# A change to a kernel

A Trainium2 kernel in raw Bass. Each change is traced through the code before it is run; then its result is given, and at the end why.

## The inputs

From the reference program:

~~~python
kernel_name = 'mk_seq_postln_d2_jaxref_r8_4bf7a7'
~~~

The reference program's inputs, by name, type and shape:

~~~text
L0_attn_x: float32 [4, 512, 128]
L0_attn_wq: float32 [1024, 128]
L0_attn_w_kv_down: float32 [64, 128]
L0_attn_w_k_up: float32 [1024, 64]
L0_attn_w_v_up: float32 [1024, 64]
L0_attn_wo: float32 [128, 1024]
L0_ffn_keys: float32 [16, 128]
L0_ffn_w1: float32 [16, 512, 128]
L0_ffn_b1: float32 [16, 512]
L0_ffn_w2: float32 [16, 128, 512]
L0_ffn_b2: float32 [16, 128]
L0_ffn_rw: float32 [16, 128]
L0_ffn_rb: float32 [16]
L1_attn_Wq: float32 [128, 128]
L1_attn_Wk: float32 [128, 128]
L1_attn_Wv: float32 [128, 128]
L1_ffn_wqkv: float32 [2, 128, 1536]
L1_ffn_q_scale: float32 [2, 64]
L1_ffn_k_scale: float32 [2, 64]
L1_ffn_wo: float32 [2, 512, 128]
L1_ffn_ln_g: float32 [2, 128]
L1_ffn_ln_b: float32 [2, 128]
L1_ffn_w1: float32 [2, 128, 682]
L1_ffn_b1: float32 [2, 682]
L1_ffn_w2: float32 [2, 341, 128]
L1_ffn_b2: float32 [2, 128]
~~~

## The kernel

This version passes the check below. Parts that the changes do not touch are left out, as marked.

~~~python
from contextlib import ExitStack
import numpy as np
import concourse.bass as bass
from concourse import mybir
ALU = mybir.AluOpType
ACT = mybir.ActivationFunctionType
AX = mybir.AxisListType
F32 = mybir.dt.float32
BF16 = mybir.dt.bfloat16
F32R = mybir.dt.float32r
P = 128
NB = 4
S = 512
D = 128
TPB = S // P
NT = NB * TPB
EPS = 1e-5
# ... lines 18 to 22 left out
NE = 16
FF = 512
FB = FF // P
TOPK = 4
NH1 = 16
HD1 = 8
QUADS = NH1 // 4
# ... lines 30 to 38 left out
class Preloaded:
    def __init__(self, nc, ctx, io):
        self.loads = []
        def tile(name, shape, dt=F32):
            return ctx.enter_context(nc.sbuf_tensor("pre_" + name, shape, dt))
        def load(dst, src):
            self.loads.append((dst, src))
        self.w1 = tile("w1", [P, 2, FF + FB])
# ... lines 47 to 52 stand in the diff
        load(self.w2[:, :, :, :], io["w2T"][:, 0:2 * FB, :].rearrange("p (e f) d -> p e f d", e=2))
        self.wq, self.wk = (tile(n, [P, QUADS * P]) for n in ("wq", "wk"))
        self.wv = tile("wv", [P, P])
        self.rot = tile("rot", [P, 4 * NB])
        self.identb = tile("identb", [P, P], BF16)
        for dst, src in ((self.wq, "c_wqT"), (self.wk, "c_wkT"), (self.wv, "c_wvT"), (self.rot, "c_rot"),
                         (self.identb, "identb")):
            load(dst[:, :], io[src])
# ... lines 61 to 84 left out
class Norm:
    def __init__(self, nc, ctx, keep, ps, banks, ready, counts, prefix):
        def sb(name, shape):
            return ctx.enter_context(nc.sbuf_tensor(prefix + name, shape, F32))
        def sem(name):
            return nc.alloc_semaphore(prefix + name)
        self.nc, self.keep, self.ps, self.banks, self.ready, self.counts = nc, keep, ps, banks, ready, counts
        self.stats = sb("stats", [P, NT, 6])
        self.mv = sb("mv", [P, NT, 2])
        self.var = sb("var", [P, NT])
        self.rstd = sb("rstd", [P, NT])
        self.eps = sb("eps", [P, TPB])
        self.neg_half = sb("neg_half", [P, TPB])
        self.consts = sem("consts")
        self.stats_done = sem("stats_done")
        self.mv_done = sem("mv_done")
        self.var_done = sem("var_done")
        self.rstd_done = sem("rstd_done")
        self.norm_done = sem("norm_done")
        self.turn_mm = sem("turn_mm")
        self.turn_ev = sem("turn_ev")
    def pool(self, pool):
        nc = self.nc
        nc.gpsimd.memset(self.eps[:, :], EPS).then_inc(self.consts, 1)
        nc.gpsimd.memset(self.neg_half[:, :], -0.5).then_inc(self.consts, 1)
# ... lines 110 to 118 left out
    def vector(self, dve):
        nc, x = self.nc, self.keep["x"]
        def moments(b):
            dve.wait_ge(self.ready, self.counts[b])
            for t in range(b * TPB, (b + 1) * TPB):
                nc.vector.bn_stats(self.stats[:, t, :], x[:, t, :]).then_inc(self.stats_done, 1)
            dve.wait_ge(self.stats_done, TPB * (b + 1))
            for t in range(b * TPB, (b + 1) * TPB):
                ins = nc.vector.bn_aggr(self.mv[:, t, :], self.stats[:, t, :])
            ins.then_inc(self.mv_done, 1)
        def normalise(b):
            dve.wait_ge(self.rstd_done, b + 1)
            for t in range(b * TPB, (b + 1) * TPB):
                ins = nc.vector.tensor_scalar(x[:, t, :], x[:, t, :], self.mv[:, t, 0:1], self.rstd[:, t:t + 1],
                                              ALU.subtract, ALU.mult)
            ins.then_inc(self.norm_done, 1)
# ... lines 135 to 139 left out
    def tensor(self, pe):
        for b in range(NB):
            pe.wait_ge(self.norm_done, b + 1)
            for t in range(TPB):
                ins = self.nc.tensor.transpose(self.ps[:, self.banks[b], t * P:(t + 1) * P],
                                               self.keep["x"][:, b * TPB + t, :], self.keep["ident"][:, :])
            ins.then_inc(self.turn_mm, 1)
    def scalar(self, act):
        for b in range(NB):
            act.wait_ge(self.turn_mm, b + 1)
            self.nc.scalar.activation(self.keep["xT"][:, b, :], self.ps[:, self.banks[b], :],
                                      ACT.Copy).then_inc(self.turn_ev, 1)
def wait_past(eng, sem, count):
    if not isinstance(count, int) or count > 0:
        eng.wait_ge(sem, count)
def attention0(nc, ctx, io, keep):
    def sb(name, shape, dt=F32):
        return ctx.enter_context(nc.sbuf_tensor("a_" + name, shape, dt))
    def sem(name):
        return nc.alloc_semaphore("a_" + name)
    ps = keep["ps"]
# ... lines 161 to 178 left out
    qkT = sb("qkT", [P, 2, 2, S])
    negmax = sb("negmax", [P, NU])
    den = sb("den", [P, 2, NU])
    rden = sb("rden", [P, NU])
    rden_x = sb("rden_x", [P, S])
    prob = sb("prob", [P, 4, S])
# ... lines 185 to 196 stand in the diff
    o_ld = sem("o_ld")
    pre_ld = sem("pre_ld")
    set_mm = sem("set_mm")
# ... lines 200 to 206 stand in the diff
    rope_mul = sem("rope_mul")
    rope_add = sem("rope_add")
    qkT_mm = sem("qkT_mm")
# ... lines 210 to 217 left out
    recip = sem("recip")
    r_wide = sem("r_wide")
    r_mm = sem("r_mm")
# ... lines 221 to 233 stand in the diff
            step(b, b, False)
        with eng.Fori(1, NP0 - 1) as h:
            for b in range(NB):
                step(h * NB + b, b, False)
        for b in range(NB):
            step(NI - NB + b, b, b == NB - 1)
    def later(n):
        return not isinstance(n, int) or n > 0
# ... lines 242 to 246 left out
    def _(sp):
        def load(dst, src):
            sp.dma_start(dst, src).then_inc(w_ld, 16)
        def load_later(dst, src):
            sp.dma_start(dst, src).then_inc(o_ld, 16)
        load(wd[:, :], io["wd"])
        load(wkT[:, :], io["wkT"])
        load(wqk[:, :, 0:P], io["wqT"].rearrange("c (h n) -> c h n", h=NP0))
        load(xT, io["xT"].rearrange("c (b n) -> c b n", b=NB))
        load(wdT[:, :], io["wdT"])
        load(cos[:, :, :], io["cos0"].rearrange("(t p) d -> p t d", p=P))
        load(sin[:, :, :], io["sin0"].rearrange("(t p) d -> p t d", p=P))
        load(cmask[:, :], io["cmask"])
        load(identb[:, :], io["identb"])
        load(ident[:, :], io["ident"])
# ... lines 262 to 270 stand in the diff
    @block.gpsimd
    def _(pool):
        nc.gpsimd.memset(ones[:, :], 1.0).then_inc(ones_set, 1)
        def rope_sum(n, w):
            pool.wait_ge(rope_mul, 2 * n + w + 1)
            wait_past(pool, qkT_mm, 2 * n + w - 1)
            nc.gpsimd.tensor_tensor(qk_r[:, w, :, :], qk_c[:, w, :, :], qk_s[:, w, :, :], ALU.add
                                    ).then_inc(rope_add, 1)
        def widen(n):
            pool.wait_ge(recip, n + 1)
            wait_past(pool, r_mm, n)
            nc.gpsimd.tensor_tensor(rden_x[:, :].rearrange("p (u d) -> p u d", u=NU),
                                    rden[:, :, None].broadcast_to([P, NU, LAT]),
                                    ones[:, None, 0:LAT].broadcast_to([P, NU, LAT]), ALU.mult).then_inc(r_wide, 1)
        rope_sum(0, 0)
        rope_sum(0, 1)
        pool.wait_ge(ones_set, 1)
        def step(n, b, final):
            if not final:
                rope_sum(n + 1, 0)
            if later(n):
                widen(n - 1)
            if not final:
# ... lines 294 to 300 stand in the diff
        nc.scalar.activation(wqk[:, :, P:2 * P], ps[:, 0:2, :].rearrange("p a (h n) -> p (a h) n", n=P),
                             ACT.Copy).then_inc(set_ev, 1)
        act.wait_ge(lat_mm, 1)
        nc.scalar.activation(lat[:, :, :], ps[:, 4:6, :].rearrange("p a (t l) -> p (a t) l", l=LAT), ACT.Copy
                             ).then_inc(lat_ev, 1)
        def copy_qkT(n, b, w):
            act.wait_ge(qkT_mm, 2 * n + w + 1)
            nc.scalar.activation(qkT[:, b % 2, w, :], qk_ps, ACT.Copy).then_inc(qkT_ev, 1)
        def exp(n, b, p, j):
# ... lines 310 to 313 left out
            nc.scalar.activation(prob[:, u % 4, 0:width(p)], score_ps(b, p, j)[:, 0:width(p)], ACT.Exp,
                                 bias=negmax[:, u:u + 1],
                                 accum_out=den[:, b % 2, 2 * i + j:2 * i + j + 1]).then_inc(exp_done, 1)
        def copy_pT(n, p):
            act.wait_ge(pT_mm, NU * n + 2 * p + 2)
            nc.scalar.activation(probT[:, 1, 0:width(p)], ps[:, 5, 0:width(p)], ACT.Copy).then_inc(pT_ev[1], 1)
        def copy_o(n):
            act.wait_ge(o_mm, n + 1)
            wait_past(act, o_norm, n)
            nc.scalar.activation(o_sb[:, :], o_ps, ACT.Copy).then_inc(o_ev, 1)
        copy_qkT(0, 0, 0)
        copy_qkT(0, 0, 1)
        act.wait_ge(set_mm, 2)
        nc.scalar.activation(wvo[:, :, :], ps[:, 6:8, :].rearrange("p a (h n) -> p (a h) n", n=P),
                             ACT.Copy).then_inc(set_ev, 1)
        def step(n, b, final):
# ... lines 330 to 345 left out
            if not final:
                copy_qkT(n + 1, b + 1, 1)
            copy_pT(n, 2)
# ... lines 349 to 355 stand in the diff
        nc.vector.tensor_scalar(wqk[:, :, 0:P], wqk[:, :, 0:P], SCALE, None, ALU.mult).then_inc(wq_scaled, 1)
        def rope(n, w):
            h = HD0 // 2
# ... lines 359 to 361 left out
            nc.vector.tensor_tensor(qk_c[:, w, :, :].rearrange("p t (g d) -> p t g d", d=HD0), src,
                                    cos[:, :, None, :].broadcast_to([P, TPB, 2, HD0]), ALU.mult)
# ... lines 364 to 377 left out
        def reciprocal(n, b):
            dve.wait_ge(exp_done, NU * (n + 1))
            wait_past(dve, r_wide, n)
            nc.vector.reciprocal(rden[:, :], den[:, b % 2, :]).then_inc(recip, 1)
        def normalise(n):
            dve.wait_ge(r_mm, n + 1)
            dve.wait_ge(o_ev, n + 1)
            wait_past(dve, y_mm, n)
            nc.vector.tensor_tensor(oT[:, :], m_ps, o_sb[:, :], ALU.mult).then_inc(o_norm, 1)
        def add_y(n, b):
            dve.wait_ge(y_mm, n + 1)
            wait_past(dve, y_add, n - NB + 1)
            ts = slice(b * TPB, (b + 1) * TPB)
            nc.vector.tensor_tensor(x[:, ts, :], m_ps.rearrange("p (t d) -> p t d", d=D), x[:, ts, :],
# ... lines 392 to 398 stand in the diff
            rowmax(n, b, 0, 1)
            if later(n):
                copy_pT(n - 1, 3)
# ... lines 402 to 419 left out
                add_y(n - 1, before)
        each(dve, step)
        copy_pT(NI - 1, 3)
# ... lines 423 to 436 stand in the diff
        for a in range(2):
            ins = nc.tensor.matmul(ps[:, a, :], wd[:, :], wkT[:, a * 512:(a + 1) * 512], start=True, stop=True)
        ins.then_inc(set_mm, 1)
        for n in range(NT):
            ins = nc.tensor.matmul(ps[:, 4 + n // 8, (n % 8) * LAT:(n % 8 + 1) * LAT],
                                   xT[:, n // TPB, (n % TPB) * P:(n % TPB + 1) * P], wdT[:, :], start=True, stop=True)
# ... lines 443 to 499 left out
        def spread(n):
            pe.wait_ge(r_wide, n + 1)
            wait_past(pe, y_add, n)
# ... lines 503 to 511 left out
                                       start=True, stop=True)
            ins.then_inc(y_mm, 1)
        for w in range(2):
# ... lines 515 to 521 stand in the diff
                ins = nc.tensor.matmul(ps[r, 6 + h // 4, (h % 4) * P:(h % 4 + 1) * P], wv[r, h, :], woT[r, h, :],
                                       start=True, stop=True)
        ins.then_inc(set_mm, 1)
        pe.wait_ge(lat_ev, 1)
        def step(n, b, final):
# ... lines 527 to 554 left out
        each(pe, step)
        values(NI - 1, NB - 1, 2)
        turn_p(NI - 1, 3)
# ... lines 558 to 576 stand in the diff
    def sem(name):
        return nc.alloc_semaphore("m_" + name)
# ... lines 579 to 590 stand in the diff
    tops = sb("tops", [P, NT, TOPK])
    tope = sb("tope", [P, NT, TOPK])
    topz = sb("topz", [P, NT])
    topr = sb("topr", [P, NT])
    topw = sb("topw", [P, NT, TOPK])
    hit = sb("hit", [P, NT, TOPK, NE])
    hitw = sb("hitw", [P, NT, TOPK, NE])
    gates = sb("gates", [P, NT, NE])
# ... lines 599 to 615 stand in the diff
    b2_mm = sem("b2_mm")
    b2_add = sem("b2_add")
    w_split = sem("w_split")
    held = sem("held")
    x_high = sem("x_high")
    x_low = sem("x_low")
    high_done = sem("high_done")
    low_done = sem("low_done")
    up_mm = sem("up_mm")
# ... lines 625 to 633 stand in the diff
            sp.dma_start(gate_all[:, k, :], gates_d[bass.ds(e, 1), :].broadcast_to([P, NB * S])).then_inc(g_ld[k], 16)
        sp.wait_ge(gT_ev, NB)
        sp.dma_start(gates_d, gatesT[:, :]).then_inc(g_st, 16)
# ... lines 637 to 639 left out
        with sp.Fori(1, NE // 2) as pair:
            for k in range(2):
                e = pair * 2 + k
                sp.wait_ge(gelu_done, FB * NB * (e - 1))
                sp.sem_inc(held, 1)
                sp.wait_ge(w_split, 4 * (e - 1))
                sp.sem_inc(held, 1)
                sp.dma_start(w1[:, k, :], io["w1T"][:, bass.ds(e, 1), :].rearrange("d a f -> d (a f)")
                             ).then_inc(w1_ld[k], 16)
                sp.dma_start(w2[:, k, :, :], io["w2T"][:, bass.ds(e * FB, FB), :]).then_inc(w2_ld[k], 16)
                sp.wait_ge(acc_done, NB * (e - 1) + NB)
                sp.sem_inc(held, 1)
# ... lines 652 to 658 stand in the diff
            nc.gpsimd.tensor_copy(w1p[:, k, 0, :], w1[:, k, 0:FF]).then_inc(w_split, 1)
# ... lines 660 to 665 stand in the diff
            nc.gpsimd.tensor_copy(w2p[:, k, 0, :, :], w2[:, k, :, :]).then_inc(w_split, 1)
# ... lines 667 to 685 stand in the diff
                nc.scalar.activation(hidp[:, c % 2, 0, f, :], hid[:, c % 2, f, :], ACT.Copy).then_inc(high_done, 1)
            for f in range(FB):
                act.wait_ge(up_mm, n * FB + f + 1)
                act.wait_ge(low_done, n * FB + f + 1)
                nc.scalar.activation(hid[:, c % 2, f, :], ps[:, f, :], ACT.Gelu, bias=w1[:, k, FF + f:FF + f + 1]
                                     ).then_inc(gelu_done, 1)
# ... lines 692 to 822 stand in the diff
    def sem(name):
        return nc.alloc_semaphore("c_" + name)
    ps = keep["ps"]
    m_ps = ps[:, 7, :]
    o_ps = ps[:, 6, :]
    shT_ps = m_ps.bitcast(BF16)[:, 0:S]
    pre = keep["pre"]
# ... lines 830 to 842 left out
    x, xT, ident = keep["x"], keep["xT"], keep["ident"]
    v1_zero = sem("v1_zero")
    shp_zero = sem("shp_zero")
    ones_set = sem("ones_set")
# ... lines 847 to 870 left out
    norm = Norm(nc, ctx, keep, ps, [0, 1, 2, 3], x_add, [QUADS * (b + 1) for b in range(NB)], "cn_")
# ... lines 872 to 876 left out
    def pair(turn):
        return slice(2 * (turn % 3), 2 * (turn % 3) + 2)
    def wait_pair(pe, turn):
        if turn < 3:
            return
        last = turn - 3
# ... lines 883 to 890 left out
    def split(k):
        return k // NUNIT, k % NUNIT // 2, 2 * (k % 2)
    @block.gpsimd
    def _(pool):
# ... lines 895 to 908 left out
        def add(m):
# ... lines 910 to 984 left out
    def _(dve):
# ... lines 986 to 1011 left out
        def normalise(m):
            dve.wait_ge(oT_mm, m + 1)
            if m:
                dve.wait_ge(x_add, m)
            o4 = m_ps.rearrange("p (t g c) -> p t g c", t=TPB, g=4)
            nc.vector.reciprocal(rcp[:, :, :], o4[:, :, :, HD1]).then_inc(rcp_done, 1)
            dve.wait_ge(rcp_done, m + 1)
            nc.vector.tensor_tensor(att[:, :, :, :], o4[:, :, :, 0:HD1],
                                    rcp[:, :, :, None].broadcast_to([P, TPB, 4, HD1]), ALU.mult
                                    ).then_inc(att_done, 1)
# ... lines 1022 to 1189 left out
def local_attention(nc, ctx, io, keep, layer):
# ... lines 1191 to 1194 left out
    def sb(name, shape, dt=F32):
        return ctx.enter_context(nc.sbuf_tensor(f"l{layer}_sb_" + name, shape, dt))
    def sem(name):
        return nc.alloc_semaphore(f"l{layer}_" + name)
    ps = keep["ps"]
# ... lines 1200 to 1204 left out
    pre = keep["pre"]
# ... lines 1206 to 1213 left out
    neg_half = sb("neg_half", [P, 2 * NH2])
# ... lines 1215 to 1228 left out
    ones = sb("ones", [P, HD2])
    o_sb = sb("o_sb", [P, INNER])
    oT = sb("oT", [P, INNER])
    x, ident = keep["x"], keep["ident"]
# ... lines 1233 to 1262 left out
    y_add = sem("y_add")
# ... lines 1264 to 1314 left out
        def step(n, t):
            norms(n + 1, (t + 1) % TPB)
            widen(n)
            rope_s(n + 2, (t + 2) % TPB)
        each_tile(pool, step)
    @block.scalar
    def _(act):
# ... lines 1322 to 1345 left out
        def exps(n, t, k):
# ... lines 1347 to 1351 left out
            for i in range(2):
                u = head(k, i)
                ins = nc.scalar.activation(prob[:, k % 2, i, WIN + c.start:2 * P],
                                           ps[:, 2 + k % 2, i * KEYS + c.start:(i + 1) * KEYS], ACT.Exp,
                                           bias=negmax[:, u:u + 1], scale=rn[:, t, u:u + 1], accum_out=den[:, t % 2, u:u + 1])
# ... lines 1357 to 1374 left out
        def step(n, t):
            exps(n, t, 0)
            exps(n, t, 1)
            if not first(n):
                copy_o(n - 1)
            copy_pT(n, t, 1)
            copy_qk(n + 2)
            exps(n, t, 2)
            exps(n, t, 3)
            copy_qT(n + 1, (t + 1) % TPB)
            copy_pT(n, t, 3)
            copy_kT(n + 1, (t + 1) % TPB)
            squares(n + 2)
            copy_v(n + 2, (t + 2) % TPB)
# ... lines 1389 to 1391 left out
    def _(dve):
# ... lines 1393 to 1442 left out
        def reciprocal(n, t):
            dve.wait_ge(exp_done, PAIRS * (n + 1))
            wait_past(dve, r_wide, n)
            nc.vector.reciprocal(rden[:, :], den[:, t % 2, :]).then_inc(recip, 1)
        def normalise(n):
            dve.wait_ge(r_mm, n + 1)
            dve.wait_ge(o_ev, n + 1)
            wait_past(dve, y_mm, n)
            nc.vector.tensor_tensor(oT[:, :], m_ps, o_sb[:, :], ALU.mult).then_inc(o_norm, 1)
# ... lines 1452 to 1460 left out
        def step(n, t):
# ... lines 1462 to 1480 left out
    def _(pe):
# ... lines 1482 to 1562 left out
        def step(n, t):
# ... lines 1564 to 1584 left out
def gated_mlp(nc, ctx, io, keep, layer):
    def sb(name, shape, dt=F32):
        return ctx.enter_context(nc.sbuf_tensor(f"g{layer}_sb_" + name, shape, dt))
    def sem(name):
        return nc.alloc_semaphore(f"g{layer}_" + name)
    ps = keep["ps"]
    pre = keep["pre"]
    w1, w2, b1, lgb = pre.m_w1[layer], pre.m_w2[layer], pre.m_b1[layer], pre.m_lgb[layer]
    hT = sb("hT", [P, S])
    stats = sb("stats", [P, NT, 6])
    mv = sb("mv", [P, NT, 2])
    var = sb("var", [P, NT])
    rstd = sb("rstd", [P, NT])
    eps = sb("eps", [P, TPB])
    neg_half = sb("neg_half", [P, TPB])
# ... lines 1600 to 1603 left out
    x, xT, ident = keep["x"], keep["xT"], keep["ident"]
# ... lines 1605 to 1608 left out
    stats_done = sem("stats_done")
    mv_done = sem("mv_done")
    var_done = sem("var_done")
    rstd_done = sem("rstd_done")
# ... lines 1613 to 1617 left out
    gelu_done = sem("gelu_done")
    hid_done = sem("hid_done")
    y_mm = sem("y_mm")
    y_add = sem("y_add")
# ... lines 1622 to 1666 left out
    def _(dve):
        dve.wait_ge(inited, 4)
        def moments(b):
            dve.wait_ge(h_mm, b + 1)
            for t in range(TPB):
                nc.vector.bn_stats(stats[:, b * TPB + t, :], ps[:, 1, t * P:(t + 1) * P]).then_inc(stats_done, 1)
            dve.wait_ge(stats_done, TPB * (b + 1))
            for t in range(TPB):
                ins = nc.vector.bn_aggr(mv[:, b * TPB + t, :], stats[:, b * TPB + t, :])
            ins.then_inc(mv_done, 1)
        def normalise(b):
            dve.wait_ge(rstd_done, b + 1)
            if b:
                dve.wait_ge(hn_mm, b)
            for t in range(TPB):
                n = b * TPB + t
                ins = nc.vector.tensor_scalar(hn[:, t, :], ps[:, 1, t * P:(t + 1) * P], mv[:, n, 0:1],
                                              rstd[:, n:n + 1], ALU.subtract, ALU.mult)
            ins.then_inc(hn_done, 1)
# ... lines 1686 to 1706 left out
    def _(pe):
        def turn(bank, src, done):
            for t in range(TPB):
                ins = nc.tensor.transpose(ps[:, bank, t * P:(t + 1) * P], src(t), ident[:, :])
            ins.then_inc(done, 1)
        def turn_x(b):
            if b:
                pe.wait_ge(x1_ev, 2 * b)
            turn(0, lambda t: x[:, b * TPB + t, :], x1_mm)
# ... lines 1716 to 1726 left out
        def up(b):
# ... lines 1728 to 1755 left out
        for b in range(NB):
# ... lines 1757 to 1762 left out
            pe.wait_ge(y_add, b + 1)
# ... lines 1764 to 1770 left out
def finish(nc, ctx, keep, out):
    ps = keep["ps"]
    summed = nc.alloc_semaphore("f_summed")
    stored = nc.alloc_semaphore("f_stored")
    norm = Norm(nc, ctx, keep, ps, [0, 1, 2, 3], summed, [1, 2, 3, 4], "fn_")
# ... lines 1776 to 1781 left out
    def _(dve):
        for b in range(NB):
            ts = slice(b * TPB, (b + 1) * TPB)
            nc.vector.tensor_tensor(x[:, ts, :], x[:, ts, :], x3[:, ts, :], ALU.add).then_inc(summed, 1)
        norm.vector(dve)
    @block.sync
    def _(sp):
        for b in range(NB):
            ts = slice(b * TPB, (b + 1) * TPB)
            sp.wait_ge(norm.norm_done, b + 1)
            sp.dma_start(out[b].rearrange("(t p) d -> p t d", p=P), x[:, ts, :]).then_inc(stored, 16)
        sp.wait_ge(stored, 16 * NB)
def program(nc, io, out):
    with ExitStack() as ctx:
        def tile(name, shape):
            return ctx.enter_context(nc.sbuf_tensor("keep_" + name, shape, F32))
        def run(phase, *args):
            with nc.cleanup_on_exit(), ExitStack() as inner:
# ... lines 1800 to 1806 stand in the diff
            run(phase, io, keep)
        keep["x3"] = tile("x3", [P, NT, D])
# ... lines 1809 to 1819 left out
def shape_constants():
# ... lines 1821 to 1831 left out
    turn = np.concatenate([(cos + sin)[:, :4], (cos - sin)[:, 4:]], 1).T
# ... lines 1833 to 1839 left out
    scale = (base[None, :] ** power[:, None]).astype(f32)
    scale = np.concatenate([scale, scale], 1)
# ... lines 1842 to 1887 left out
    io = {name: nc.dram_tensor(name, a.shape, mybir.dt.from_np(a.dtype), kind="ExternalInput").ap()
          for name, a in arrays.items()}
# ... lines 1890 to 1893 left out
~~~

## The check

Each version is built for the chip and then run in the instruction-level simulator with its race detector on. The run must end, and the outputs must be finite and agree with the reference within bounds. A version can fail by a data race, a semaphore race, a deadlock, NaN or inf, wrong values, a read of memory that it has not written, or a refusal by the build. The simulator fills memory that was never written with NaN and refuses most reads of bytes that still belong to an earlier tile. The race detector takes semaphore waits and drains, with what follows from them, as order. Queue order serves between TensorE's matmuls and transposes, except in the row-tile case below; on another engine it does not order a compute instruction's write after an earlier compute instruction's read, whatever the distance. It also counts as data races, when nothing orders them, two engines on one PSUM bank and 32-partition quadrant, reads included; two matmuls from different row tiles of one tiling mode into one bank and quadrant; and two Pool instructions in which different Q7 cores both read or both write the same 16 partitions, the cores being counted from each operand's start partition. A wait on an engine's compute instruction covers its earlier compute instructions. Most reads of SBUF or PSUM bytes last written under another tensor's name are refused, padding included.

## Change 1, to the kernel above

~~~diff
--- before.py
+++ after.py
@@ -47,6 +47,10 @@
         self.w2 = tile("w2", [P, 2, FB, D])
         self.b2 = tile("b2", [NE, D])
         self.iota = tile("iota", [P, NE])
+        self.keysT, self.rwT, self.rb = (tile(n, [P, NE]) for n in ("keysT", "rwT", "rb"))
+        load(self.keysT[:, :], io["keysT"])
+        load(self.rwT[:, :], io["rwT"])
+        load(self.rb[:, :], io["rb"].broadcast_to([P, NE]))
         load(self.iota[:, :], io["iota"])
         load(self.b2[:, :], io["b2"])
         load(self.w1[:, :, :], io["w1T"][:, 0:2, :])
@@ -185,12 +189,6 @@
     probT = sb("probT", [P, 2, S])
     o_sb = sb("o_sb", [P, S])
     oT = sb("oT", [P, S])
-    keysT = sb("keysT", [P, NE])
-    rwT = sb("rwT", [P, NE])
-    router = sb("router", [P, NE])
-    keys2 = sb("keys2", [P, NE])
-    rbrow = sb("rbrow", [1, NE])
-    rbias = sb("rbias", [1, NE])
     ones = sb("ones", [P, P])
     x, xT, ident = keep["x"], keep["xT"], keep["ident"]
     w_ld = sem("w_ld")
@@ -200,7 +198,6 @@
     set_ev = sem("set_ev")
     ones_set = sem("ones_set")
     wq_scaled = sem("wq_scaled")
-    rt1 = sem("rt1")
     lat_mm = sem("lat_mm")
     lat_ev = sem("lat_ev")
     qk_mm = sem("qk_mm")
@@ -221,13 +218,10 @@
     o_norm = sem("o_norm")
     y_mm = sem("y_mm")
     y_add = sem("y_add")
-    lg_mm = sem("lg_mm")
-    lg_ev = sem("lg_ev")
     NWEIGHTS = 10
-    NLATER = 5
+    NLATER = 3
     NI = NP0 * NB
     SCALE = HD0 ** -0.5
-    norm = Norm(nc, ctx, keep, ps, [0, 1, 2, 3], y_add, [NI - NB + b + 1 for b in range(NB)], "an_")
     block = ctx.enter_context(nc.Block())
     def each(eng, step):
         for b in range(NB):
@@ -262,9 +256,6 @@
         load_later(wv[:, :, :], io["wv"].rearrange("(h q) l -> q h l", q=P))
         load_later(woT[:, :, :], io["woT"].rearrange("(h q) n -> q h n", q=P))
         load_later(x[:, :, :], io["x"])
-        load_later(keysT[:, :], io["keysT"])
-        load_later(rwT[:, :], io["rwT"])
-        load_later(rbrow[:, :], io["rb"])
         for dst, src in keep["pre"].loads:
             sp.dma_start(dst, src).then_inc(pre_ld, 16)
         sp.wait_ge(pre_ld, 16 * len(keep["pre"].loads))
@@ -294,7 +285,6 @@
                 rope_sum(n + 1, 1)
         each(pool, step)
         widen(NI - 1)
-        norm.pool(pool)
     @block.scalar
     def _(act):
         act.wait_ge(set_mm, 1)
@@ -349,7 +339,6 @@
         each(act, step)
         copy_pT(NI - 1, 3)
         copy_o(NI - 1)
-        norm.scalar(act)
     @block.vector
     def _(dve):
         dve.wait_ge(w_ld, 16 * NWEIGHTS)
@@ -392,7 +381,7 @@
                                     ALU.add).then_inc(y_add, 1)
         rope(0, 0)
         rope(0, 1)
-        dve.wait_ge(o_ld, 16 * (NLATER + 1))
+        dve.wait_ge(o_ld, 16 * NLATER)
         def step(n, b, final):
             before = (b - 1) % NB
             rowmax(n, b, 0, 0)
@@ -423,14 +412,6 @@
         reciprocal(NI - 1, NB - 1)
         normalise(NI - 1)
         add_y(NI - 1, NB - 1)
-        nc.vector.scalar_tensor_tensor(router[:, :], keysT[:, :], 2.0, rwT[:, :], ALU.mult, ALU.add).then_inc(rt1, 1)
-        nc.vector.tensor_tensor(keys2[:, :], keysT[:, :], keysT[:, :], ALU.mult).then_inc(rt1, 1)
-        norm.vector(dve)
-        dve.wait_ge(set_mm, 3)
-        nc.vector.tensor_tensor(rbias[:, :], rbrow[:, :], ps[0:1, 4, 0:NE], ALU.subtract).then_inc(rt1, 1)
-        dve.wait_ge(lg_mm, 1)
-        nc.vector.tensor_copy(keep["logits"][:, :, :], ps[:, 5, 0:NT * NE].rearrange("p (t e) -> p t e", e=NE)
-                              ).then_inc(lg_ev, 1)
     @block.tensor
     def _(pe):
         pe.wait_ge(w_ld, 16 * NWEIGHTS)
@@ -515,7 +496,7 @@
             project(0, 0, w)
         for w in range(2):
             turn_qk(0, w)
-        pe.wait_ge(o_ld, 16 * (NLATER + 1))
+        pe.wait_ge(o_ld, 16 * NLATER)
         for h in range(NP0):
             for j in range(2):
                 r = slice(64 * j, 64 * j + 64)
@@ -558,19 +539,6 @@
         values(NI - 1, NB - 1, 3)
         spread(NI - 1)
         output(NI - 1)
-        norm.tensor(pe)
-        pe.wait_ge(rt1, 2)
-        pe.wait_ge(ones_set, 1)
-        nc.tensor.matmul(ps[0:1, 4, 0:NE], ones[:, 0:1], keys2[:, :], start=True, stop=True).then_inc(set_mm, 1)
-        pe.wait_ge(rt1, 3)
-        for n in range(NT):
-            if n % TPB == 0:
-                pe.wait_ge(norm.turn_ev, n // TPB + 1)
-            c = slice(n * NE, (n + 1) * NE)
-            nc.tensor.matmul(ps[:, 5, c], xT[:, n // TPB, (n % TPB) * P:(n % TPB + 1) * P], router[:, :],
-                             start=True, stop=False)
-            ins = nc.tensor.matmul(ps[:, 5, c], ones[0:1, :], rbias[:, :], start=False, stop=True)
-        ins.then_inc(lg_mm, 1)
 def experts0(nc, ctx, io, keep):
     def sb(name, shape, dt=F32):
         return ctx.enter_context(nc.sbuf_tensor("m_" + name, shape, dt))
@@ -579,12 +547,28 @@
     ps = keep["ps"]
     pre = keep["pre"]
     w1, w2, b2, iota = pre.w1, pre.w2, pre.b2, pre.iota
+    keysT, rwT, rb = pre.keysT, pre.rwT, pre.rb
     w1p = sb("w1p", [P, 2, 2, FF], F32R)
     w2p = sb("w2p", [P, 2, 2, FB, D], F32R)
     xp = sb("xp", [P, 2, NB, S], F32R)
     gates_d = nc.dram_tensor("m_gates_d", (NE, NB * S), F32).ap()
     gate_all = sb("gate_all", [P, 2, NB * S])
     gated = sb("gated", [P, 2, S])
+    stats = sb("stats", [P, 2, NT, 6])
+    mv = sb("mv", [P, 2, NT, 2])
+    var = sb("var", [P, 2, NT])
+    rstd = sb("rstd", [P, 2, NT])
+    nmean = sb("nmean", [P, NT])
+    nbias = sb("nbias", [P, NT])
+    eps = sb("eps", [P, TPB])
+    neg_half = sb("neg_half", [P, TPB])
+    neg_one = sb("neg_one", [P, TPB])
+    ones = sb("ones", [P, P])
+    keys_x2 = sb("keys_x2", [P, NE])
+    keys_sq = sb("keys_sq", [P, NE])
+    router = sb("router", [P, NE])
+    rbias = sb("rbias", [P, NE])
+    logits = sb("logits", [P, NT, NE])
     top = sb("top", [P, NT, 8])
     topi = sb("topi", [P, NT, 8], mybir.dt.uint32)
     topf = sb("topf", [P, NT, TOPK])
@@ -599,17 +583,31 @@
     gatesT = sb("gatesT", [NE, NB * S])
     hid = sb("hid", [P, 2, FB, S])
     hidp = sb("hidp", [P, 2, 2, FB, S], F32R)
-    x, xT, logits, ident = keep["x"], keep["xT"], keep["logits"], keep["ident"]
+    x, xT, ident = keep["x"], keep["xT"], keep["ident"]
     w1_ld = [sem(f"w1_ld{k}") for k in range(2)]
     w2_ld = [sem(f"w2_ld{k}") for k in range(2)]
     g_st = sem("g_st")
     g_ld = [sem(f"g_ld{k}") for k in range(2)]
+    consts = sem("consts")
+    route_step = sem("route_step")
+    stats_done = sem("stats_done")
+    mv_done = sem("mv_done")
+    norm_step = sem("norm_step")
+    rstd_done = sem("rstd_done")
+    norm_done = sem("norm_done")
+    turn_mm = sem("turn_mm")
+    turn_ev = sem("turn_ev")
+    sq_mm = sem("sq_mm")
+    bias_done = sem("bias_done")
+    lg_mm = sem("lg_mm")
+    lg_ev = sem("lg_ev")
     mul_done = sem("mul_done")
     x_mm = sem("x_mm")
     x_ev = sem("x_ev")
     top_done = sem("top_done")
     topi_done = sem("topi_done")
     gate_step = sem("gate_step")
+    top_sub = sem("top_sub")
     top_exp = sem("top_exp")
     gT_mm = sem("gT_mm")
     gT_ev = sem("gT_ev")
@@ -625,9 +623,25 @@
     gelu_done = sem("gelu_done")
     down_mm = sem("down_mm")
     acc_done = sem("acc_done")
+    fin_norm = sem("fin_norm")
+    fin_mm = sem("fin_mm")
+    fin_ev = sem("fin_ev")
     STEPS = NE * NB
-    norm = Norm(nc, ctx, keep, ps, [0, 1, 2, 3], x_ev, [1, 2, 3, 4], "mn_")
+    TURN = [4, 5, 6, 4]
     block = ctx.enter_context(nc.Block())
+    def tiles(b):
+        return slice(b * TPB, (b + 1) * TPB)
+    def each_step(eng, step):
+        def pair_of(pair, last):
+            for k in range(2):
+                for c in range(NB):
+                    step(pair * (2 * NB) + (k * NB + c), pair * 2 + k, k, c, last and k == 1)
+        pair_of(0, False)
+        with eng.Fori(1, NE // 2 - 1) as pair:
+            pair_of(pair, False)
+        pair_of(NE // 2 - 1, True)
+    def at(n, k):
+        return isinstance(n, int) and n == k
     @block.sync
     def _(sp):
         def spread(e, k):
@@ -652,7 +666,7 @@
                 spread(e, k)
     @block.gpsimd
     def _(pool):
-        def split(e, k):
+        def split_up(e, k):
             wait_past(pool, w1_ld[k], 16 * (e // 2))
             wait_past(pool, up_mm, FB * NB * (e - 1))
             pool.sem_inc(held, 1)
@@ -660,6 +674,7 @@
             pool.wait_ge(w_split, 4 * e + 1)
             nc.gpsimd.tensor_tensor(w1p[:, k, 1, :], w1[:, k, 0:FF], w1p[:, k, 0, :], ALU.subtract
                                     ).then_inc(w_split, 1)
+        def split_down(e, k):
             wait_past(pool, w2_ld[k], 16 * (e // 2))
             wait_past(pool, down_mm, NB * (e - 1))
             pool.sem_inc(held, 1)
@@ -667,19 +682,53 @@
             pool.wait_ge(w_split, 4 * e + 3)
             nc.gpsimd.tensor_tensor(w2p[:, k, 1, :, :], w2[:, k, :, :], w2p[:, k, 0, :, :], ALU.subtract
                                     ).then_inc(w_split, 1)
-        split(0, 0)
-        split(1, 1)
+        def deviation(i, b):
+            t = tiles(b)
+            r = NB * i + b
+            pool.wait_ge(mv_done, r + 1)
+            nc.gpsimd.tensor_tensor(var[:, i, t], mv[:, i, t, 1], eps[:, :], ALU.add).then_inc(norm_step, 1)
+            if i == 0:
+                nc.gpsimd.tensor_tensor(nmean[:, t], mv[:, 0, t, 0], neg_one[:, :], ALU.mult).then_inc(norm_step, 1)
+            pool.wait_ge(norm_step, 2 * (b + 1) if i == 0 else 2 * NB + b + 1)
+            nc.gpsimd.tensor_tensor(rstd[:, i, t], var[:, i, t], neg_half[:, :], ALU.pow).then_inc(rstd_done, 1)
+            if i == 0:
+                pool.wait_ge(rstd_done, 2 * b + 1)
+                nc.gpsimd.tensor_tensor(nbias[:, t], nmean[:, t], rstd[:, 0, t], ALU.mult).then_inc(rstd_done, 1)
+        nc.gpsimd.memset(eps[:, :], EPS).then_inc(consts, 1)
+        nc.gpsimd.memset(neg_half[:, :], -0.5).then_inc(consts, 1)
+        nc.gpsimd.memset(neg_one[:, :], -1.0).then_inc(consts, 1)
+        nc.gpsimd.memset(ones[:, :], 1.0).then_inc(consts, 1)
+        pool.wait_ge(consts, 4)
+        nc.gpsimd.tensor_tensor(keys_sq[:, :], keysT[:, :], keysT[:, :], ALU.mult).then_inc(route_step, 1)
+        nc.gpsimd.tensor_tensor(keys_x2[:, :], keysT[:, :], keysT[:, :], ALU.add).then_inc(route_step, 1)
+        pool.wait_ge(route_step, 2)
+        nc.gpsimd.tensor_tensor(router[:, :], keys_x2[:, :], rwT[:, :], ALU.add).then_inc(route_step, 1)
+        deviation(0, 0)
+        deviation(0, 1)
+        split_up(0, 0)
+        deviation(0, 2)
+        deviation(0, 3)
+        split_down(0, 0)
+        split_up(1, 1)
+        split_down(1, 1)
         with pool.Fori(1, NE // 2) as pair:
             for k in range(2):
-                split(pair * 2 + k, k)
-        pool.wait_ge(w_split, 4 * NE)
-        pool.sem_inc(w_split, 2)
-        norm.pool(pool)
+                split_up(pair * 2 + k, k)
+                split_down(pair * 2 + k, k)
+        for b in range(NB):
+            deviation(1, b)
     @block.scalar
     def _(act):
-        for b in range(NB):
-            nc.scalar.activation(xp[:, 0, b, :], xT[:, b, :], ACT.Copy).then_inc(x_high, 1)
-        act.wait_ge(x_low, NB)
+        def normalise(b):
+            act.wait_ge(rstd_done, 2 * (b + 1))
+            for t in range(b * TPB, (b + 1) * TPB):
+                ins = nc.scalar.activation(x[:, t, :], x[:, t, :], ACT.Identity, scale=rstd[:, 0, t:t + 1],
+                                           bias=nbias[:, t:t + 1])
+            ins.then_inc(norm_done, 1)
+        def copy_xT(b):
+            act.wait_ge(turn_mm, b + 1)
+            nc.scalar.activation(xT[:, b, :], ps[:, TURN[b], :], ACT.Copy).then_inc(turn_ev, 1)
+            nc.scalar.activation(xp[:, 0, b, :], ps[:, TURN[b], :], ACT.Copy).then_inc(x_high, 1)
         def gelus(n, c, k):
             def high(f):
                 act.wait_ge(gelu_done, n * FB + f + 1)
@@ -692,131 +741,248 @@
                 if f:
                     high(f - 1)
             high(FB - 1)
+        def copy_x(b):
+            act.wait_ge(x_mm, b + 1)
+            nc.scalar.activation(x[:, tiles(b), :], ps[:, 6 + b % 2, :].rearrange("p (t d) -> p t d", d=D), ACT.Copy
+                                 ).then_inc(x_ev, 1)
+        def copy_fin(b):
+            act.wait_ge(fin_mm, b + 1)
+            nc.scalar.activation(xT[:, b, :], ps[:, 6 + b % 2, :], ACT.Copy).then_inc(fin_ev, 1)
+        normalise(0)
+        normalise(1)
+        copy_xT(0)
+        normalise(2)
+        copy_xT(1)
+        normalise(3)
+        copy_xT(2)
+        copy_xT(3)
+        act.wait_ge(top_sub, 1)
+        nc.scalar.activation(tope[:, :, :], tops[:, :, :], ACT.Exp).then_inc(top_exp, 1)
         gelus(0, 0, 0)
-        act.wait_ge(gate_step, 2)
-        nc.scalar.activation(tope[:, :, :], tops[:, :, :], ACT.Exp).then_inc(top_exp, 1)
         for b in range(NB):
             act.wait_ge(gT_mm, b + 1)
-            nc.scalar.activation(gatesT[:, b * S:(b + 1) * S], ps[0:NE, 4 + b, :], ACT.Copy).then_inc(gT_ev, 1)
-        with act.Fori(0, NE // 2) as pair:
-            for k in range(2):
-                for c in range(NB):
-                    n = pair * (2 * NB) + (k * NB + c)
-                    gelus(n + 1, (c + 1) % NB, (k + (c + 1) // NB) % 2)
-        for b in range(NB):
-            act.wait_ge(x_mm, b + 1)
-            nc.scalar.activation(x[:, b * TPB:(b + 1) * TPB, :], ps[:, 4 + b, :].rearrange("p (t d) -> p t d", d=D),
-                                 ACT.Copy).then_inc(x_ev, 1)
-        norm.scalar(act)
+            nc.scalar.activation(gatesT[:, b * S:(b + 1) * S], ps[0:NE, 6 + b % 2, :], ACT.Copy).then_inc(gT_ev, 1)
+        def step(n, e, k, c, last):
+            if not (last and c == NB - 1):
+                gelus(n + 1, (c + 1) % NB, (k + (c + 1) // NB) % 2)
+            if last and c >= 1:
+                copy_x(c - 1)
+            if last and c >= 2:
+                copy_fin(c - 2)
+        each_step(act, step)
+        copy_x(NB - 1)
+        copy_fin(NB - 2)
+        copy_fin(NB - 1)
     @block.vector
     def _(dve):
-        for b in range(NB):
+        def moments(i, b):
+            for t in range(b * TPB, (b + 1) * TPB):
+                nc.vector.bn_stats(stats[:, i, t, :], x[:, t, :]).then_inc(stats_done, 1)
+            dve.wait_ge(stats_done, TPB * (NB * i + b + 1))
+            for t in range(b * TPB, (b + 1) * TPB):
+                ins = nc.vector.bn_aggr(mv[:, i, t, :], stats[:, i, t, :])
+            ins.then_inc(mv_done, 1)
+        def low_x(b):
             dve.wait_ge(x_high, b + 1)
-            nc.vector.tensor_tensor(xp[:, 1, b, :], xT[:, b, :], xp[:, 0, b, :], ALU.subtract
-                                          ).then_inc(x_low, 1)
-        nc.vector.memset(gates[:, 0, 0:1], 0.0).then_inc(low_done, 2 * FB)
+            nc.vector.tensor_tensor(xp[:, 1, b, :], ps[:, TURN[b], :], xp[:, 0, b, :], ALU.subtract
+                                    ).then_inc(x_low, 1)
+        def take_logits(b):
+            dve.wait_ge(lg_mm, b + 1)
+            dve.wait_ge(bias_done, 1)
+            nc.vector.tensor_tensor(logits[:, tiles(b), :],
+                                    ps[:, 7, b * TPB * NE:(b + 1) * TPB * NE].rearrange("p (t e) -> p t e", e=NE),
+                                    rbias[:, None, :].broadcast_to([P, TPB, NE]), ALU.add).then_inc(lg_ev, 1)
+        def tops_of(b):
+            dve.wait_ge(lg_ev, b + 1)
+            for t in range(b * TPB, (b + 1) * TPB):
+                nc.vector.max(top[:, t, :], logits[:, t, :]).then_inc(top_done, 1)
         def lows(n, c):
             for f in range(FB):
                 dve.wait_ge(high_done, n * FB + f + 1)
                 nc.vector.tensor_tensor(hidp[:, c % 2, 1, f, :], hid[:, c % 2, f, :], hidp[:, c % 2, 0, f, :],
                                         ALU.subtract).then_inc(low_done, 1)
+        def finish_norm(b):
+            dve.wait_ge(rstd_done, 2 * NB + b + 1)
+            for t in range(b * TPB, (b + 1) * TPB):
+                ins = nc.vector.tensor_scalar(x[:, t, :], x[:, t, :], mv[:, 1, t, 0:1], rstd[:, 1, t:t + 1],
+                                              ALU.subtract, ALU.mult)
+            ins.then_inc(fin_norm, 1)
+        def second_moments(b):
+            dve.wait_ge(x_ev, b + 1)
+            moments(1, b)
+        nc.vector.memset(gates[:, 0, 0:1], 0.0).then_inc(low_done, 2 * FB)
+        moments(0, 0)
+        moments(0, 1)
+        dve.wait_ge(sq_mm, 1)
+        nc.vector.tensor_tensor(rbias[:, :], rb[:, :], ps[:, 7, NT * NE:(NT + 1) * NE], ALU.subtract
+                                ).then_inc(bias_done, 1)
+        moments(0, 2)
+        moments(0, 3)
+        low_x(0)
+        take_logits(0)
+        low_x(1)
+        take_logits(1)
+        tops_of(0)
+        low_x(2)
+        take_logits(2)
+        tops_of(1)
+        low_x(3)
+        take_logits(3)
+        tops_of(2)
+        tops_of(3)
+        dve.wait_ge(top_done, NT)
+        nc.vector.tensor_tensor(tops[:, :, :], top[:, :, 0:TOPK], top[:, :, 0:1].broadcast_to([P, NT, TOPK]),
+                                ALU.subtract).then_inc(top_sub, 1)
         for t in range(NT):
-            nc.vector.max(top[:, t, :], logits[:, t, :]).then_inc(top_done, 1)
-        for t in range(NT):
-            dve.wait_ge(top_done, t + 1)
             nc.vector.max_index(topi[:, t, :], top[:, t, :], logits[:, t, :]).then_inc(topi_done, 1)
         dve.wait_ge(topi_done, NT)
         nc.vector.tensor_copy(topf[:, :, :], topi[:, :, 0:TOPK]).then_inc(gate_step, 1)
-        nc.vector.tensor_tensor(tops[:, :, :], top[:, :, 0:TOPK], top[:, :, 0:1].broadcast_to([P, NT, TOPK]),
-                                ALU.subtract).then_inc(gate_step, 1)
+        dve.wait_ge(top_exp, 1)
+        nc.vector.tensor_reduce(topz[:, :], tope[:, :, :], AX.X, ALU.add).then_inc(gate_step, 1)
         dve.wait_ge(gate_step, 1)
         nc.vector.tensor_tensor(hit[:, :, :, :], topf[:, :, :, None].broadcast_to([P, NT, TOPK, NE]),
                                 iota[:, None, None, :].broadcast_to([P, NT, TOPK, NE]), ALU.is_equal
                                 ).then_inc(gate_step, 1)
-        dve.wait_ge(top_exp, 1)
-        nc.vector.tensor_reduce(topz[:, :], tope[:, :, :], AX.X, ALU.add).then_inc(gate_step, 1)
+        dve.wait_ge(gate_step, 2)
+        nc.vector.reciprocal(topr[:, :], topz[:, :]).then_inc(gate_step, 1)
         dve.wait_ge(gate_step, 4)
-        nc.vector.reciprocal(topr[:, :], topz[:, :]).then_inc(gate_step, 1)
-        dve.wait_ge(gate_step, 5)
         nc.vector.tensor_tensor(topw[:, :, :], tope[:, :, :], topr[:, :, None].broadcast_to([P, NT, TOPK]),
                                 ALU.mult).then_inc(gate_step, 1)
-        dve.wait_ge(gate_step, 6)
+        dve.wait_ge(gate_step, 5)
         nc.vector.tensor_tensor(hitw[:, :, :, :], hit[:, :, :, :], topw[:, :, :, None].broadcast_to([P, NT, TOPK, NE]),
                                 ALU.mult).then_inc(gate_step, 1)
-        dve.wait_ge(gate_step, 7)
+        dve.wait_ge(gate_step, 6)
         nc.vector.tensor_reduce(gates[:, :, :], hitw[:, :, :, :].rearrange("p t k e -> p t e k"), AX.X, ALU.add
                                 ).then_inc(gate_step, 1)
         nc.vector.memset(gated[:, 1, 0:1], 0.0).then_inc(acc_done, NB)
         nc.vector.memset(gated[:, 0, 0:1], 0.0).then_inc(mul_done, 2)
         lows(0, 0)
-        with dve.Fori(0, NE // 2) as pair:
-            for k in range(2):
-                for c in range(NB):
-                    n = pair * (2 * NB) + (k * NB + c)
-                    lows(n + 1, (c + 1) % NB)
-                    if c == 0:
-                        dve.wait_ge(g_ld[k], 16 * (pair + 1))
-                    dve.wait_ge(down_mm, n + 1)
-                    dve.wait_ge(acc_done, n + NB - 1)
-                    nc.vector.tensor_tensor(gated[:, c % 2, :], ps[:, 4 + c % 2, :],
-                                            gate_all[:, k, c * S:(c + 1) * S], ALU.mult).then_inc(mul_done, 1)
-                    dve.wait_ge(mul_done, n + 3)
-                    nc.vector.tensor_tensor(xT[:, c, :], xT[:, c, :], gated[:, c % 2, :], ALU.add
-                                            ).then_inc(acc_done, 1)
-        dve.wait_ge(acc_done, NB + STEPS)
-        for b in range(NB):
-            dve.wait_ge(b2_mm, b + 1)
-            nc.vector.tensor_tensor(xT[:, b, :], ps[:, 4 + b, :], xT[:, b, :], ALU.add).then_inc(b2_add, 1)
-        norm.vector(dve)
+        def step(n, e, k, c, last):
+            if not (last and c == NB - 1):
+                lows(n + 1, (c + 1) % NB)
+            if c == 0:
+                dve.wait_ge(g_ld[k], 16 * (e // 2 + 1) if isinstance(e, int) else 16 * ((e - k) // 2 + 1))
+            if at(e, 1):
+                dve.wait_ge(b2_add, c + 1)
+            dve.wait_ge(down_mm, n + 1)
+            dve.wait_ge(acc_done, n + NB - 1)
+            nc.vector.tensor_tensor(gated[:, c % 2, :], ps[:, 4 + c % 2, :],
+                                    gate_all[:, k, c * S:(c + 1) * S], ALU.mult).then_inc(mul_done, 1)
+            dve.wait_ge(mul_done, n + 3)
+            nc.vector.tensor_tensor(xT[:, c, :], xT[:, c, :], gated[:, c % 2, :], ALU.add
+                                    ).then_inc(acc_done, 1)
+            if isinstance(n, int) and n < NB:
+                dve.wait_ge(b2_mm, c + 1)
+                dve.wait_ge(acc_done, NB + n + 1)
+                nc.vector.tensor_tensor(xT[:, c, :], ps[:, 6 + c % 2, :], xT[:, c, :], ALU.add).then_inc(b2_add, 1)
+            if last and c >= 2:
+                finish_norm(c - 2)
+            if last and c >= 1:
+                second_moments(c - 1)
+        each_step(dve, step)
+        finish_norm(NB - 2)
+        second_moments(NB - 1)
+        finish_norm(NB - 1)
     @block.tensor
     def _(pe):
         passes = ((0, 0), (1, 0), (0, 1))
+        def turn(b):
+            pe.wait_ge(norm_done, b + 1)
+            if b == 3:
+                pe.wait_ge(turn_ev, 1)
+                pe.wait_ge(x_low, 1)
+            for t in range(TPB):
+                ins = nc.tensor.transpose(ps[:, TURN[b], t * P:(t + 1) * P], x[:, b * TPB + t, :], ident[:, :])
+            ins.then_inc(turn_mm, 1)
+        def route(b):
+            pe.wait_ge(turn_ev, b + 1)
+            pe.wait_ge(route_step, 3)
+            for t in range(TPB):
+                n = b * TPB + t
+                ins = nc.tensor.matmul(ps[:, 7, n * NE:(n + 1) * NE], xT[:, b, t * P:(t + 1) * P], router[:, :],
+                                       start=True, stop=True)
+            ins.then_inc(lg_mm, 1)
+        def turn_gates(b):
+            if b >= 2:
+                pe.wait_ge(gT_ev, b - 1)
+            for t in range(TPB):
+                ins = nc.tensor.transpose(ps[0:NE, 6 + b % 2, t * P:(t + 1) * P], gates[:, b * TPB + t, :],
+                                          ident[:, :])
+            ins.then_inc(gT_mm, 1)
+        def bias_down(b):
+            pe.wait_ge(gT_ev, NB)
+            if b >= 2:
+                pe.wait_ge(b2_add, b - 1)
+            nc.tensor.matmul(ps[:, 6 + b % 2, :], b2[:, :], gatesT[:, b * S:(b + 1) * S], start=True, stop=True
+                             ).then_inc(b2_mm, 1)
         def up(n, c, k):
             for f in range(FB):
-                wait_past(pe, gelu_done, n * FB - FB + f + 1 if not isinstance(n, int) else 0)
+                wait_past(pe, gelu_done, n * FB - FB + f + 1)
                 for i, (a, b) in enumerate(passes):
                     ins = nc.tensor.matmul(ps[:, f, :], w1p[:, k, a, f * P:(f + 1) * P], xp[:, b, c, :],
                                            start=(i == 0), stop=(i == 2))
                 ins.then_inc(up_mm, 1)
-        pe.wait_ge(x_low, NB)
+        def turn_x(b):
+            pe.wait_ge(acc_done, NB + STEPS - NB + b + 1)
+            if b >= 2:
+                pe.wait_ge(fin_ev, b - 1)
+            for t in range(TPB):
+                ins = nc.tensor.transpose(ps[:, 6 + b % 2, t * P:(t + 1) * P], xT[:, b, t * P:(t + 1) * P],
+                                          ident[:, :])
+            ins.then_inc(x_mm, 1)
+        def turn_fin(b):
+            pe.wait_ge(fin_norm, b + 1)
+            for t in range(TPB):
+                ins = nc.tensor.transpose(ps[:, 6 + b % 2, t * P:(t + 1) * P], x[:, b * TPB + t, :], ident[:, :])
+            ins.then_inc(fin_mm, 1)
+        pe.wait_ge(consts, 4)
+        pe.wait_ge(route_step, 1)
+        nc.tensor.matmul(ps[:, 7, NT * NE:(NT + 1) * NE], ones[:, :], keys_sq[:, :], start=True, stop=True
+                         ).then_inc(sq_mm, 1)
+        turn(0)
+        turn(1)
+        route(0)
+        turn(2)
+        route(1)
+        turn(3)
+        route(2)
+        route(3)
         pe.wait_ge(w_split, 2)
+        pe.wait_ge(x_low, 1)
         up(0, 0, 0)
-        pe.wait_ge(gate_step, 8)
-        for b in range(NB):
-            for t in range(TPB):
-                ins = nc.tensor.transpose(ps[0:NE, 4 + b, t * P:(t + 1) * P], gates[:, b * TPB + t, :], ident[:, :])
-            ins.then_inc(gT_mm, 1)
-        pe.wait_ge(gT_ev, NB)
-        with pe.Fori(0, NE // 2) as pair:
-            for k in range(2):
-                e = pair * 2 + k
-                for c in range(NB):
-                    n = pair * (2 * NB) + (k * NB + c)
-                    if c == NB - 1:
-                        pe.wait_ge(w_split, 4 * (e + 1) + 2)
-                        up(n + 1, 0, 1 - k)
-                    else:
-                        up(n + 1, c + 1, k)
-                    if c == 0:
-                        pe.wait_ge(w_split, 4 * (e + 1))
-                    pe.wait_ge(low_done, (n + 1) * FB + 2 * FB)
-                    pe.wait_ge(mul_done, n + 1)
-                    for f in range(FB):
-                        for i, (a, b) in enumerate(passes):
-                            ins = nc.tensor.matmul(ps[:, 4 + c % 2, :], w2p[:, k, a, f, :], hidp[:, c % 2, b, f, :],
-                                                   start=(f == 0 and i == 0), stop=(f == FB - 1 and i == 2))
-                    ins.then_inc(down_mm, 1)
-        pe.wait_ge(acc_done, NB + STEPS)
-        for b in range(NB):
-            nc.tensor.matmul(ps[:, 4 + b, :], b2[:, :], gatesT[:, b * S:(b + 1) * S], start=True, stop=True
-                             ).then_inc(b2_mm, 1)
-        for b in range(NB):
-            pe.wait_ge(b2_add, b + 1)
-            for t in range(TPB):
-                ins = nc.tensor.transpose(ps[:, 4 + b, t * P:(t + 1) * P], xT[:, b, t * P:(t + 1) * P], ident[:, :])
-            ins.then_inc(x_mm, 1)
-        pe.wait_ge(gelu_done, FB * (STEPS + 1))
-        norm.tensor(pe)
+        def step(n, e, k, c, last):
+            if not (last and c == NB - 1):
+                if c == NB - 1:
+                    pe.wait_ge(w_split, 4 * (e + 1) + 2)
+                    up(n + 1, 0, 1 - k)
+                else:
+                    if at(e, 0):
+                        pe.wait_ge(x_low, c + 2)
+                    up(n + 1, c + 1, k)
+            if at(n, 0):
+                pe.wait_ge(lg_ev, NB)
+                pe.wait_ge(gate_step, 7)
+                for b in range(NB):
+                    turn_gates(b)
+            if c == 0:
+                pe.wait_ge(w_split, 4 * (e + 1))
+            pe.wait_ge(low_done, (n + 1) * FB + 2 * FB)
+            pe.wait_ge(mul_done, n + 1)
+            for f in range(FB):
+                for i, (a, b) in enumerate(passes):
+                    ins = nc.tensor.matmul(ps[:, 4 + c % 2, :], w2p[:, k, a, f, :], hidp[:, c % 2, b, f, :],
+                                           start=(f == 0 and i == 0), stop=(f == FB - 1 and i == 2))
+            ins.then_inc(down_mm, 1)
+            if isinstance(n, int) and n < NB:
+                bias_down(c)
+            if last and c >= 1:
+                turn_x(c - 1)
+            if last and c >= 2:
+                turn_fin(c - 2)
+        each_step(pe, step)
+        turn_x(NB - 1)
+        turn_fin(NB - 2)
+        turn_fin(NB - 1)
 def attention1(nc, ctx, io, keep):
     def sb(name, shape, dt=F32):
         return ctx.enter_context(nc.sbuf_tensor("c_sb_" + name, shape, dt))
@@ -1800,7 +1966,7 @@
                 phase(nc, inner, *args)
         ps = ctx.enter_context(nc.psum_tensor("ps", [P, 8, 512], F32))
         xT_full = tile("xT", [P, NB, S + 1])
-        keep = dict(ps=ps, x=tile("x", [P, NT, D]), logits=tile("logits", [P, NT, NE]), ident=tile("ident", [P, P]),
+        keep = dict(ps=ps, x=tile("x", [P, NT, D]), ident=tile("ident", [P, P]),
                     xT_full=xT_full, xT=xT_full[:, :, 1:S + 1], xT_pad=xT_full[:, :, 0:1],
                     pre=Preloaded(nc, ctx, io))
         for phase in (attention0, experts0, attention1):
~~~

### Trace

1. Hunks in order.
- `Preloaded` gains `keysT`, `rwT`, `rb` (broadcast to [P, NE]), loaded on `pre_ld`.
- `attention0` loses the router tiles, `rt1`, `lg_mm`, `lg_ev`, its `Norm` and three loads; `NLATER` 5 to 3; `o_ld` waits change from `NLATER + 1` to `NLATER`.
- `experts0` gains norm and router tiles, a local `logits`, new semaphores, `TURN = [4, 5, 6, 4]`, `each_step`.
- Pool: split halves, `deviation`, router constants; the extra `w_split` increment goes.
- ACT: `normalise`, `copy_xT` (TURN banks), `copy_x`, `copy_fin` (banks 6/7).
- DVE: `moments`, `low_x`, `take_logits` (bank 7), gate chain reordered, `b2` add moved.
- PE: `turn`, `route` (bank 7), `turn_gates`, `bias_down`, `turn_x`, `turn_fin`.
- `keep["logits"]` removed.

2. Does `o_ld` reach its wait? The printed passing loads are wv, woT, x, keysT, rwT, rbrow: six, and the old wait was 16·(5+1) = 96. Now there are three loads and the wait is 16·3 = 48. The counts agree. SP waits for all of `pre_ld` at the end of `attention0`; the phase boundary in `run` is left out.

3. Pool constants. `pool.wait_ge(consts, 4)` precedes every use. `router` follows `wait_ge(route_step, 2)`. In `deviation(0, b)`, `norm_step` reaches 2(b+1) after `var` and `nmean`, and `rstd_done` goes 2b+1 then 2b+2. ACT `normalise(b)` waits 2(b+1): 2 for b=0, 8 for b=3. For i=1 the waits are 9..12, matching `finish_norm`. ACT's write of `x` follows `bn_stats` through `stats_done`, `mv_done` and `rstd_done`. Closed.

4. TURN banks. `copy_xT(b)` waits `turn_mm` b+1; DVE `low_x(b)` reads the same bank after `x_high` b+1, incremented by the second ACT read, which covers the first. `turn(3)` reuses bank 4 after `turn_ev >= 1` and `x_low >= 1`, so both readers of b=0 are done. These accesses are ordered.

5. Bank 7, first use. PE writes columns 256..271 with the `keys_sq` matmul and increments `sq_mm`; DVE reads them for `rbias` after `wait_ge(sq_mm, 1)`. Is `route(0)`, writing bank 7 columns 0..63, ordered after that DVE read? It waits `turn_ev >= 1` and `route_step >= 3`. `turn_ev` 1 comes from `copy_xT(0)`, which ACT issues after `normalise(1)`, whose wait `rstd_done >= 4` rests on `mv_done >= 2`, the last instruction of `moments(0, 1)`. The `rbias` subtraction comes after `moments(0, 1)` on DVE, so that wait does not cover it. `route_step` is Pool only. No printed PE wait names `bias_done`. So the PE write of `route(0)` and the DVE read for `rbias` are on bank 7, all four quadrants, with nothing between them. The Trainium skill, PSUM — Partial Sum Buffer, states that two engines on one bank and quadrant collide even at disjoint columns, and the check counts this as a data race.

6. Bank 7, later routes. `turn(2)` waits `norm_done >= 3`, which rests on `mv_done >= 3`, after `rbias`, so `route(1)` is clear of that read. Is `route(1)` (columns 64..127) ordered against `take_logits(0)` (reads 0..63 after `lg_mm >= 1`)? `route(1)` waits `turn_ev >= 2`, ACT only, which traces back to `moments(0, 2)` at most. DVE issues `take_logits(0)` after `moments(0, 3)` and `low_x(0)`, with no wait on `lg_mm >= 2`. Neither precedes the other. `route(2)` inherits `x_low >= 1` from `turn(3)`; `low_x(0)` precedes `take_logits(0)`, so that read stays uncovered, as does `take_logits(1)`. `route(3)` waits `turn_ev >= 4` and is likewise unordered against `take_logits(0..2)`. The first PE wait on `lg_ev` stands in `step(0)`, after all four routes. Several more unordered pairs on bank 7.

7. Deadlock in the prologue? PE `turn(0)`, `turn(1)` need `norm_done` 1, 2, from ACT, Pool and DVE moments, with no PE dependency except `sq_mm` before `moments(0, 2)`, which PE issues first. `turn(3)` needs `x_low >= 1`, from `low_x(0)` after `moments(0, 3)` and `x_high >= 1`. `take_logits(0)` needs `route(0)`, issued earlier. Pool `split_up(0, 0)` has only zero or negative counts, skipped by `wait_past`. The prologue runs through, so the accesses of steps 5 and 6 are reached.

8. Step 0. PE `up(0)` needs `w_split >= 2`, `x_low >= 1`. ACT does the Exp after `top_sub`, then `gelus(0)`, whose `low_done` wait of 1..4 is met by the memset's 8. PE `up(1)` waits `gelu_done` 1..4 and `x_low >= 2`. `gate_step` counts: topf 1, topz 2, hit 3, topr 4, topw 5, hitw 6, gates 7; waits 1, 2, 4, 5, 6 and PE's 7 fit. `turn_gates` follows `lg_ev >= 4`, which covers `low_x(0..3)` on banks 4, 5, 6, and b >= 2 waits `gT_ev` b−1. The down matmul at n=0 waits `low_done >= 12` (8 plus `lows(0)`), `mul_done >= 1`. No cycle appears.

9. `b2` path. `bias_down(c)` waits `gT_ev >= 4`, and for c=2 `b2_add >= 1`, freeing bank 6. DVE adds after `b2_mm` c+1 and `acc_done >= 5 + n`, its own accumulate. At e=1 the wait `b2_add >= c+1` precedes the next accumulate. `xT` reads by `route` are covered through `lg_mm`. Sound.

10. Loop counts. `each_step` runs pair 0, pairs 1..6 in `Fori`, then pair 7. `g_ld[k]` wait: 16 for e=0, 1; 16·(pair+1) inside; 128 for e=14, 15. The symbolic `(e - k) // 2` depends on builder code that is not printed. The last step skips `up(64)`, so `w_split >= 66` is never awaited; the highest wait is 64, and removing `sem_inc(w_split, 2)` is consistent.

11. Tail. `turn_x(b)` waits `acc_done >= 65 + b`, the accumulate of n = 60 + b. `copy_x(b)` follows `x_mm`; `turn_fin(b)` waits `fin_norm`, behind `second_moments(b)` and `x_ev`, so the bank is read before reuse. `turn_x(2)` comes at c=3 after `turn_fin(0)` from c=2, and waits `fin_ev >= 1`; ACT issues `copy_fin(0)` at c=2. DVE `finish_norm(0)` at c=2 follows `second_moments(0)` at c=1. `turn_x(3)` waits `fin_ev >= 2`, produced at c=3. The chain ends.

12. Operands and space. Each DVE instruction has one PSUM input; Pool touches SBUF only. New tiles add a few KiB per partition against removed `Norm` and `logits` tiles; the total cannot be formed.

13. Weighing. Counts match, no cycle was found, and values follow the old formula. The missing order on bank 7 is in the wait graph itself, so it holds on every schedule: first `route(0)` against the `rbias` read, then `route(1..3)` against `take_logits`. The forecast is a data race by PSUM bank conflict early in `experts0`, with a build refusal as a small residual risk.

Verdict before the run: it fails with a data race (chance of passing: 3 in 100).

### Result

The version failed with a data race.

~~~text
PsumBankConflict: PSUM bank conflict (core 0): PE WRITE(ps) and the earlier DVE READ(ps) both use PSUM bank 7, partitions 0-31, and nothing orders them: the earlier instruction is DVE instruction #691 and engine PE is only synchronized with DVE instructions through #690.
Prior Instruction I-4064 : DVE TensorTensor wait:S[m_sq_mm]>=1 out=[dt.float32@m_rbias_set:[[16, 128], [1, 16]]] in=[dt.float32@pre_rb_set:[[16, 128], [1, 16]], dt.float32@ps_set+3840:[[4096, 128], [1, 16]]] op=AluOpType.subtract  update:S[m_bias_done]++1
Current Instruction I-4685 :  PE Matmult wait:S[m_route_step]>=3 out=[dt.float32@ps_set+3584:[[4096, 128], [1, 16]]] in=[dt.float32@m_router_set:[[16, 128], [1, 16]], dt.float32@keep_xT_set+1:[[2052, 128], [1, 128]]] start_tensor_calc=True stop_tensor_calc=True tile_size=(128, 128) tile_position=(0, 0) 
~~~

## Trying a fix

Steps 5 and 6 found this fault. PE I-4685 is `route(0)` and DVE #691 (I-4064) the `rbias` read; PE knows DVE only through #690. `route(0)` needs `bias_done`, and each later route needs `lg_ev >= b` against `take_logits(b - 1)`.

~~~diff
--- before.py
+++ after.py
@@ -898,4 +898,8 @@
             pe.wait_ge(turn_ev, b + 1)
             pe.wait_ge(route_step, 3)
+            if b:
+                pe.wait_ge(lg_ev, b)
+            else:
+                pe.wait_ge(bias_done, 1)
             for t in range(TPB):
                 n = b * TPB + t
~~~

Every bank 7 write in the prologue now follows the last DVE read there. The new risk is a cycle: `take_logits(b - 1)` needs `route(b - 1)` and `low_x(b - 1)`, whose transpose PE issued earlier, so none closes. The `Exp` on ACT still follows all routes. The tail keeps its order through `fin_norm` and `fin_ev`. What remains is a hidden second fault, in left-out lines or in the symbolic `g_ld` count. A pass is likely. Chance of passing: 85 in 100.

The patched version passed the check.

The run confirms that both bank 7 faults are gone and that no cycle or second fault shows; the patched version was not run on a chip. The patch cures the fault, giving up overlap of `route(b)` with `take_logits(b - 1)`. The forecast's "Every bank 7 write" is false: the `keys_sq` matmul precedes those reads. The `bias_done` wait could stand before the `route(0)` call. No run tested either wait alone.

## Why change 1 failed

The rule comes from the check and from the Trainium skill, PSUM — Partial Sum Buffer: two engines on one bank and quadrant need an order, even at disjoint columns.

The earlier kernel kept the key sums in bank 4 and the logits in bank 5, copied once after `lg_mm`.

A chip is exposed whenever the accesses overlap in time: that page reports a collision error and wrong reads.

The trace in hindsight. Step 5 decided it and named the reported pair. Step 6 holds in the code, though no run reported its pairs; the patched version orders them through `lg_ev`.

Step 7 is false in "only zero or negative counts": `split_up(0, 0)` also has `pool.wait_ge(w_split, 4 * e + 1)`, a count of 1, met by its own `tensor_copy`. Step 12 is false in "Each DVE instruction has one PSUM input": `moments` and the gate chain have none; the right value is at most one.

Step 2 is false in saying that the phase boundary in `run` is left out: `with nc.cleanup_on_exit(), ExitStack() as inner:` is printed and `phase(nc, inner, *args)` stands in the diff; only what `cleanup_on_exit` does is not shown. The build settles the doubts of steps 10 and 12: `(e - k) // 2` is accepted and the tiles fit.

To carry over. When a change packs several matmul results into one PSUM bank and lets another engine read some while TensorE writes others, follow each TensorE write's waits back to the last reader instruction they cover. Disjoint columns give no protection; a separate bank, disjoint 32-partition quadrants or a wait on the reader does.
